# A change to a kernel

A Trainium2 kernel in raw Bass. Each change is traced through the code before it is run; then its result is given, and at the end why.

## The inputs

From the reference program:

~~~python
kernel_name = 'mk_hybrid_d1_jaxref_r8_f259c6'
~~~

The reference program's inputs, by name, type and shape:

~~~text
L0_attn_a_x: float32 [16, 256, 128]
L0_attn_a_head_dim_mask: int32 [128]
L0_attn_a_w_q: float32 [128, 128]
L0_attn_a_w_k: float32 [128, 128]
L0_attn_a_w_v: float32 [128, 128]
L0_attn_a_w_o: float32 [128, 128]
L0_attn_b_attn_W: float32 [128, 384]
L0_attn_b_attn_b: float32 [384]
L0_attn_b_out_W: float32 [128, 128]
L0_attn_b_out_b: float32 [128]
L0_ffn_router_w: float32 [128, 8]
L0_ffn_w1: float32 [8, 128, 512]
L0_ffn_b1: float32 [8, 512]
L0_ffn_w2: float32 [8, 512, 128]
L0_ffn_b2: float32 [8, 128]
L0_ffn_sw1: float32 [128, 512]
L0_ffn_sb1: float32 [512]
L0_ffn_sw2: float32 [512, 128]
L0_ffn_sb2: float32 [128]
~~~

## The kernel

This version passes the check below. Parts that the changes do not touch are left out, as marked.

~~~python
import math
from contextlib import ExitStack
import concourse.bass as bass
from concourse import mybir
ALU = mybir.AluOpType
ACT = mybir.ActivationFunctionType
AX = mybir.AxisListType
F32 = mybir.dt.float32
BF16 = mybir.dt.bfloat16
F32R = mybir.dt.float32r
I32 = mybir.dt.int32
U32 = mybir.dt.uint32
P = 128
SEQS, SEQ, D = 16, 256, 128
T = SEQS * SEQ
NT = T // P
PAIRS = SEQS // 2
E, F = 8, 512
# ... lines 19 to 21 left out
CHUNKS = CAP // P // CH
NCH = E * CHUNKS
PIECES = T // (CH * P)
FRONT = (10, 10)
ITEMS = PIECES + NCH
# ... lines 27 to 40 left out
HEADS, HD = 16, 8
# ... lines 42 to 45 left out
LEAD, SECOND, PLACED = 5, 8, 5
ROOT = 9
ROOT_BITS = float(0x5F3759DF)
LIMITS, GATES = 7, 14
START = 4
# ... lines 51 to 62 left out
def valid(pair):
    return 0 <= pair < PAIRS
# ... lines 65 to 69 left out
def build(nc, x_in, hd_mask, w_q, w_k, w_v, w_o, attn_W, attn_b, out_W, out_b, router_w,
          w1, b1, w2, b2, sw1, sb1, sw2, sb2, out):
    with ExitStack() as ctx:
        def sb(name, shape, dt=F32):
            return ctx.enter_context(nc.sbuf_tensor(name, shape, dt))
        def sem(name):
            return ctx.enter_context(nc.semaphore(name))
# ... lines 77 to 80 left out
        bank = [ctx.enter_context(nc.psum_tensor(f"bank{k}", [P, 512], F32)) for k in range(8)]
        ident = sb("ident", [P, P])
        before = sb("before", [P, P], BF16)
# ... lines 84 to 97 left out
        bias_rows = sb("bias_rows", [38, P]); bias_T = sb("bias_T", [P, 38])
# ... lines 99 to 149 left out
        S = Signals()
        S.const_pool = sem("const_pool")
        S.const_dve = sem("const_dve")
        S.x_head = sem("x_head")
        S.x_second = sem("x_second")
        S.x_tail = sem("x_tail")
        S.w_in = sem("w_in")
        S.wqkv_in = sem("wqkv_in")
        S.w_moe_in = sem("w_moe_in")
        S.bias_in = sem("bias_in")
        S.bias_tr = sem("bias_tr")
        S.bias_set = sem("bias_set")
        S.w_tr = sem("w_tr")
        S.w_trs = sem("w_trs")
        S.wfold_mm = sem("wfold_mm")
        S.wfold = sem("wfold")
        S.zero_set = sem("zero_set")
        S.slots_zeroed = sem("slots_zeroed")
        S.rows_zeroed = sem("rows_zeroed")
        S.bdk_zeroed = sem("bdk_zeroed")
        S.key_mask = sem("key_mask")
        S.key_mask_in = sem("key_mask_in")
        S.query_mask = sem("query_mask")
        S.query_mask_out = sem("query_mask_out")
        S.ln_stats = sem("ln_stats")
        S.ln_mv = sem("ln_mv")
        S.ln_ve = sem("ln_ve")
        S.ln_rstd = sem("ln_rstd")
        S.xn_ready = sem("xn_ready")
        S.xn_tr = sem("xn_tr")
        S.xnT_ready = sem("xnT_ready")
        S.gv_done = sem("gv_done")
        S.gT_ready = sem("gT_ready")
        S.v_ready = sem("v_ready")
        S.scores_done = sem("scores_done")
        S.max_ready = sem("max_ready")
        S.probs_ready = sem("probs_ready")
        S.probs_tr = sem("probs_tr")
        S.pT_ready = sem("pT_ready")
        S.y_done = sem("y_done")
        S.rsum_ready = sem("rsum_ready")
        S.attn_added = sem("attn_added")
        S.ln2_stats = sem("ln2_stats")
        S.ln2_mv = sem("ln2_mv")
        S.ln2_ve = sem("ln2_ve")
        S.ln2_rstd = sem("ln2_rstd")
        S.ln_nb = sem("ln_nb")
        S.ln2_nb = sem("ln2_nb")
        S.ln_nm = sem("ln_nm")
        S.ln2_nm = sem("ln2_nm")
        S.xn2_ready = sem("xn2_ready")
        S.xn2_tr = sem("xn2_tr")
        S.xn2T_ready = sem("xn2T_ready")
        S.logits_done = sem("logits_done")
        S.lead = sem("lead")
        S.exped = sem("exped")
        S.second = sem("second")
        S.counts_done = sem("counts_done")
        S.placed = sem("placed")
        S.limits = sem("limits")
        S.gated = sem("gated")
        S.slots1 = sem("slots1")
        S.slots2_even = sem("slots2_even")
        S.slots2_odd = sem("slots2_odd")
        S.xg_used = sem("xg_used")
        S.root = sem("root")
        S.row_set = sem("row_set")
        S.xT_hi = sem("xT_hi")
        S.xT_ready = sem("xT_ready")
        S.w1_hi = sem("w1_hi")
        S.sw1_split = sem("sw1_split")
        S.w1_split = sem("w1_split")
        S.bias_added = sem("bias_added")
        S.h_done = sem("h_done")
        S.h_ready = sem("h_ready")
        S.yo_done = sem("yo_done")
        S.yo_ready = sem("yo_ready")
        S.w1_in0 = sem("w1_in0")
        S.w1_in1 = sem("w1_in1")
        S.y_in0 = sem("y_in0")
        S.y_in1 = sem("y_in1")
        S.comb = sem("comb")
        S.y_used = sem("y_used")
        S.tail_scaled = sem("tail_scaled")
        S.diag_set = sem("diag_set")
        S.tail_mm = sem("tail_mm")
        S.tail_half_dve = sem("tail_half_dve")
        S.tail_dve = sem("tail_dve")
        S.stored = sem("stored")
        S.wb_in = sem("wb_in")
        S.init_b = sem("init_b")
        S.tb_done = sem("tb_done")
        S.tb_ready = sem("tb_ready")
        S.qk_done = sem("qk_done")
        S.qk32_ready = sem("qk32_ready")
        S.vb_done = sem("vb_done")
        S.vb_ready = sem("vb_ready")
        S.hilo_hi = sem("hilo_hi")
        S.hilo_done = sem("hilo_done")
        S.qks_stored0 = sem("qks_stored0")
        S.qks_stored1 = sem("qks_stored1")
        S.bdk_in0 = sem("bdk_in0")
        S.bdk_in1 = sem("bdk_in1")
        S.qc_in0 = sem("qc_in0")
        S.qc_in1 = sem("qc_in1")
        S.a_done = sem("a_done")
        S.amax_done = sem("amax_done")
        S.negT_done = sem("negT_done")
        S.neg_set = sem("neg_set")
        S.c_done = sem("c_done")
        S.exp_done = sem("exp_done")
        S.aff_done = sem("aff_done")
        S.pv_done = sem("pv_done")
        S.ot_ready = sem("ot_ready")
        S.otr_done = sem("otr_done")
        S.osum_ready = sem("osum_ready")
        S.on_ready = sem("on_ready")
        S.onT_done = sem("onT_done")
        S.onT_ready = sem("onT_ready")
        S.pr_done = sem("pr_done")
        S.xb_added = sem("xb_added")
        S.ob_added = sem("ob_added")
        S.v_set = sem("v_set")
# ... lines 273 to 296 left out
        def _(sp):
# ... lines 298 to 318 left out
            def weights(ge):
                h, e = ge % 2, ge % E
                sm = (S.w1_in0, S.w1_in1)[h]
                if ge >= 2:
                    l, last = (ge - 2) // E, CHUNKS * ((ge - 2) % E) + CHUNKS - 1
                    sp.wait_ge(S.yo_done, item_of_chunk(l, last) + 1)
# ... lines 325 to 420 left out
        def _(pool):
# ... lines 422 to 501 left out
            def dispatch(l, k):
                q, c, j = k // 8, k % 8 // 4, k % 4
                n, t = PAIRS * l + q, 4 * q + j
                if k % 4 == 0:
                    if c == 0:
                        pool.wait_ge(S.placed, PLACED * (n + 1))
# ... lines 508 to 557 left out
            def causal(t, par, g):
                U = 2 * GRP * t + GRP * par + g
                first = pt[:, g % 2, 0:2, :].rearrange("p u (j q) -> p (u j) q", j=2)[:, :, 0:P]
                second = pt[:, g % 2, 2, :].rearrange("p (j q) -> p j q", j=4)
# ... lines 562 to 609 left out
        def _(pe):
# ... lines 611 to 622 left out
            pe.matmul(bank[2][:, P:2 * P], wT[:, 2, :], wo_m[:, :], start=True, stop=True).then_inc(S.wfold_mm, 1)
            RT_, GV_, KK_, SC_, PT_, Y_, R_ = bank[0], bank[1], bank[2], bank[3:5], bank[5], bank[6], bank[7]
# ... lines 625 to 658 left out
            def a_values(n):
                par = n % 2
                pe.wait_ge(S.pT_ready, n + 1)
# ... lines 662 to 668 left out
            def r_transpose(n):
                t = 4 * (n % PAIRS)
                pe.wait_ge(S.xn2_ready, n + 1)
                if n == 0:
                    pe.wait_ge(S.bias_set, 1)
                need(pe, S.lead, LEAD * (n - 1) + 2)
                for j in range(4):
                    m = pe.transpose(R_[:, j * P:(j + 1) * P], xr[:, t + j, 0:D], ident[:, :])
                m.then_inc(S.xn2_tr, 1)
            def r_logits(n):
                t = 4 * (n % PAIRS)
                pe.wait_ge(S.xn2T_ready, n + 1)
                for j in range(4):
                    m = pe.matmul(R_[:, j * E:(j + 1) * E], xnT_all[:, (t + j) * P:(t + j + 1) * P], router[:, :], start=True, stop=True)
                m.then_inc(S.logits_done, 1)
            def counts(n, bk):
                q = n % PAIRS
                pe.wait_ge(S.second, SECOND * (n + 1))
                need(pe, S.placed, PLACED * (n - 1) + 1)
                kk, old, new = counted(bk), acc[:, (n + 1) % 2, :], acc[:, n % 2, :]
                mk = MK[:, 4 * q:4 * q + 4, :].unsqueeze(2).broadcast_to([P, 4, 2, 2 * E])
                pe.matmul(kk.rearrange("p t k e -> p t (k e)"), ones_bf[:, :], base_row[:, :].unsqueeze(1).broadcast_to([P, 4, 32]),
                          start=True, stop=False)
                pe.matmul(kk, before[:, :], mk, start=False, stop=False)
                if q > 0:
                    pe.matmul(kk.rearrange("p t k e -> p (t k) e"), ones_bf[:, :], old.unsqueeze(1).broadcast_to([P, 8, 2 * E]),
                              start=False, stop=False)
                pe.matmul(kk[:, :, 1, 0:E], ones_bf[:, :], new[:, E:2 * E].unsqueeze(1).broadcast_to([P, 4, E]), start=False, stop=False)
                for s in range(1, 4):
                    m = pe.matmul(kk[:, s:4], ones_bf[:, :], mk[:, 0:4 - s], start=False, stop=(s == 3))
                if q == PAIRS - 1:
                    m = pe.matmul(bk[:, 384:400], ones_bf[:, :], new, start=True, stop=True)
                m.then_inc(S.counts_done, 1)
            def attn_a_pair(i):
                n = 2 * i
                if valid(i):
# ... lines 705 to 710 stand in the diff
                    a_values(n)
                if 0 <= n + 3 < SEQS:
                    a_transpose(n + 3)
                if valid(i - 2):
                    counts(i - 2, KK_)
                if valid(i):
                    a_probs_transpose(n + 1)
                if 0 <= n + 2 < SEQS:
# ... lines 719 to 724 stand in the diff
                    r_logits(i - 1)
                if valid(i):
# ... lines 727 to 737 stand in the diff
                if piece_of(l, w) is not None:
                    wt = sw1_hl
                    pe.wait_ge(S.sw1_split, 2)
                else:
                    ge, c = E * l + (w - FRONT[l]) // CHUNKS, w - FRONT[l]
# ... lines 743 to 748 left out
                if w < 2 and l == 0:
                    if w == 0:
                        pe.wait_ge(S.gT_ready, SEQS)
                        pe.wait_ge(S.v_ready, SEQS)
                    else:
                        pe.wait_ge(S.placed, PLACED * (PAIRS - 3) + 1)
                        pe.wait_ge(S.probs_ready, SEQS - 1)
                if w < 2 and l == 1:
                    pe.wait_ge((S.amax_done, S.exp_done)[w], 3 * GRP * SEQS)
# ... lines 758 to 763 left out
            def second_mm(l, w):
                n = ITEMS * l + w
                if piece_of(l, w) is not None:
                    wt = sw2_s
                    pe.wait_ge(S.w_moe_in, 16 * 4)
                else:
                    wt = w2_s[(E * l + (w - FRONT[l]) // CHUNKS) % 2]
                pe.wait_ge(S.h_ready, n + 1)
                need(pe, S.yo_ready, n - 1)
                if w == 0:
                    pe.wait_ge((S.probs_ready, S.ot_ready)[l], SEQS)
                elif w == 1:
                    pe.wait_ge((S.attn_added, S.xb_added)[l], SEQS)
                elif w == 4:
                    pe.wait_ge(S.lead, LEAD * (PAIRS * (l + 1) - 1) + 2)
                for j in range(CH):
                    for f in range(FT):
                        m = pe.matmul(yb(w, l)[:, j * P:(j + 1) * P], hT[:, w % 2, f, j * P:(j + 1) * P], wt[:, f, :],
# ... lines 782 to 801 stand in the diff
                if k == 0:
                    if g == 0:
                        pe.wait_ge((S.qc_in0, S.qc_in1)[par], 64 * t + 64)
                        pe.wait_ge((S.bdk_in0, S.bdk_in1)[par], 16 * 12 * (t + 1))
# ... lines 806 to 818 left out
            def neg_transpose(t, par, g):
# ... lines 820 to 822 left out
                pe.transpose(MB[:, 0:P], negp[:, g % 2, :], ident[:, :]).then_inc(S.negT_done, 1)
# ... lines 824 to 899 left out
            def attn_b_pair(i):
                for h in range(2):
                    for g in range(GRP):
# ... lines 903 to 905 left out
                        if valid(g1[0]):
                            if g == 3 and h == 0 and valid(i - 3):
                                pe.wait_ge(S.placed, PLACED * (PAIRS + i - 3) + 1)
# ... lines 909 to 927 left out
                        if g == 2:
# ... lines 929 to 936 left out
                            if valid(i - 3) and h == 0:
                                pe.wait_ge(S.neg_set, min(2 * GRP * i + g, GRP * SEQS))
                                counts(PAIRS + i - 3, MB)
                        if i == -1 and h == 0 and g == 2:
                            first_mm(0, ITEMS - 1)
                            pe.wait_ge(S.vb_ready, 1)
                            second_mm(0, ITEMS - 2)
                            pe.wait_ge(S.qk32_ready, 1)
                            second_mm(0, ITEMS - 1)
                            pe.wait_ge(S.yo_ready, ITEMS)
                        t, par, gg = shifted_group(i, h, g, -GRP)
                        if g == 3 and valid(t):
                            if valid(i - 2):
                                if h == 0:
                                    pe.wait_ge(S.xn2T_ready, PAIRS + i - 1)
                                else:
                                    pe.wait_ge(S.lead, LEAD * (PAIRS + i - 2) + 2)
                            o_back(t, par)
            def attn_b_end():
# ... lines 956 to 967 left out
                r_transpose(n - 1)
                counts(n - 2, MB)
# ... lines 970 to 973 left out
                r_logits(n - 1)
# ... lines 975 to 977 left out
                first_mm(1, 0)
                first_mm(1, 1)
                second_mm(1, 0)
                counts(n - 1, MB)
                pe.wait_ge(S.on_ready, SEQS)
                r_transpose(n)
                first_mm(1, 2)
                r_logits(n)
                second_mm(1, 1)
# ... lines 987 to 993 stand in the diff
            for i in range(-1, PAIRS):
                attn_b_pair(i)
            attn_b_end()
            moe(1, START, ITEMS)
            second_mm(1, ITEMS - 1)
            pe.wait_ge(S.diag_set, 16)
            pe.wait_ge(S.limits, LIMITS * LAYERS)
            pe.wait_ge(S.xT_ready, ITEMS * LAYERS)
            pe.wait_ge(S.h_ready, ITEMS * LAYERS - 1)
# ... lines 1003 to 1011 left out
        def _(act):
# ... lines 1013 to 1016 left out
            act.dma_start(router[:, :], router_w).then_inc(S.bias_in, 16)
            act.dma_start(bias_rows[0:E * FT, :], b1.rearrange("e (f p) -> (e f) p", p=P)).then_inc(S.bias_in, 16)
            act.dma_start(bias_rows[E * FT:E * FT + FT, :], sb1.rearrange("(f p) -> f p", p=P)).then_inc(S.bias_in, 16)
            qkv_b = attn_b.rearrange("(h c d) -> c h d", c=3, d=8)
            act.dma_start(bias_rows[36:37, :], qkv_b[0:1].rearrange("c h d -> c h d")).then_inc(S.bias_in, 16)
            act.dma_start(bias_rows[37:38, :], qkv_b[1:2].rearrange("c h d -> c h d")).then_inc(S.bias_in, 16)
            act.wait_ge(S.wfold_mm, 1)
            act.activation(m_qk[:, :], bank[2][:, 0:P], ACT.Copy, scale=float(D) ** -0.5)
            act.activation(m_vo[:, :], bank[2][:, P:2 * P], ACT.Copy).then_inc(S.wfold, 1)
            RT_, GV_, SC_, PT_, R_ = bank[0], bank[1], bank[3:5], bank[5], bank[7]
            def xnT_copy(n):
# ... lines 1028 to 1030 left out
                act.activation(xnT[:, n % 2, :], RT_[:, 0:SEQ], ACT.Copy).then_inc(S.xnT_ready, 1)
            def v_copy(n):
                need(act, S.y_done, n - 1)
                act.activation(v_s[:, n % 2, :, :].rearrange("p a d -> p (a d)"), GV_[:, SEQ:2 * SEQ], ACT.Copy).then_inc(S.v_ready, 1)
# ... lines 1035 to 1042 left out
            def g_copy(n):
                act.wait_ge(S.gv_done, n + 1)
                need(act, S.scores_done, n)
                act.activation(gT[:, :], GV_[:, 0:SEQ], ACT.Copy).then_inc(S.gT_ready, 1)
            def p_copy(n):
                act.wait_ge(S.probs_tr, n + 1)
                need(act, S.y_done, n)
                act.activation(pT[:, :, :].rearrange("p a k -> p (a k)"), PT_[:, :], ACT.Copy).then_inc(S.pT_ready, 1)
            def r_copy(n):
                act.wait_ge(S.xn2_tr, n + 1)
                t = 4 * (n % PAIRS)
                act.activation(xnT_all[:, t * P:(t + 4) * P], R_[:, :], ACT.Copy).then_inc(S.xn2T_ready, 1)
            def gate_exps(n):
                q = n % PAIRS
                act.wait_ge(S.lead, LEAD * n + 2)
                act.activation(G[:, 4 * q:4 * q + 4, :], S_[:, :, :], ACT.Exp).then_inc(S.exped, 1)
            def attn_a_pair(i):
# ... lines 1060 to 1062 left out
                if 0 <= n + 2 < SEQS:
                    g_copy(n + 2)
                if 0 <= n + 1 < SEQS:
                    exps(n + 1)
                if 0 <= n + 2 < SEQS:
                    v_copy(n + 2)
                if 0 <= n + 3 < SEQS:
                    xnT_copy(n + 3)
                if valid(i):
# ... lines 1072 to 1077 stand in the diff
                    exps(n + 2)
                if valid(i - 1):
                    gate_exps(i - 1)
                if 0 <= n + 3 < SEQS:
# ... lines 1082 to 1093 stand in the diff
                b0 = E * FT if p is not None else FT * ((w - FRONT[l]) // CHUNKS)
                act.wait_ge(S.h_done, n + 1)
                need(act, S.yo_done, n - 1)
                for f in range(FT):
# ... lines 1098 to 1103 stand in the diff
                act.wait_ge(S.slots2_odd, 256 * (l + 1))
                if l == 0:
                    act.wait_ge(S.slots_zeroed, 16)
                    act.wait_ge(S.rows_zeroed, 16)
                by_block = x_slots[0:CH * P, :].rearrange("(i r) d -> r i d", r=BLK)
                g = NCH * l
# ... lines 1110 to 1124 stand in the diff
                            diagonal(k)
                    if l == 1 and w in TAIL_SCALE:
                        for q in TAIL_SCALE[w]:
                            scale_tail(q)
            def diagonal(k):
                t = 4 * BY_PE + k // 2
                act.wait_ge(S.gated, GATES * LAYERS)
                act.activation(diag(k), ident[:, :], ACT.Copy, scale=gate[:, k % 2, t:t + 1]).then_inc(S.diag_set, 1)
            def scale_tail(q):
                act.wait_ge(y_back[q], 32)
                act.wait_ge(S.gated, GATES * LAYERS)
                for t in range(4 * q, 4 * q + 4):
                    a = act.activation(y_all[:, 1, t, :], y_all[:, 1, t, :], ACT.Copy, scale=gate[:, 1, t:t + 1])
                a.then_inc(S.tail_scaled, 1)
            AB, CB, OB, MB, XB, ZB = bank[0:2], bank[2:4], bank[4], bank[5], bank[6], bank[7]
            def o_copy(t, par):
# ... lines 1141 to 1143 left out
                act.activation(oT[:, 0:2, :].rearrange("p g t -> p (g t)"), OB[:, :], ACT.Copy).then_inc(S.ot_ready, 1)
            def on_copy(t, par):
# ... lines 1146 to 1148 left out
                act.activation(onT[:, :], XB[:, 0:SEQ], ACT.Copy).then_inc(S.onT_ready, 1)
            def first_rows():
                rows = qk_rows[0].rearrange("(g r) a b t -> r g a b t", g=GRP)
                act.wait_ge(S.qks_stored0, 16)
                for k in range(BY_SP, 12):
                    part, j = divmod(k, 4)
                    act.dma_start(bdk[32 * part + HD * j:32 * part + HD * j + HD, 0, :, j, :].bitcast(F32),
                                  rows[HD * j:HD * j + HD, :, part % 2, 1, :]).then_inc(S.bdk_in0, 16)
                for part in range(3):
                    act.dma_start(qc[32 * part:32 * part + 32, 0, :, :].bitcast(F32), rows[:, :, part // 2, 0, :]).then_inc(S.qc_in0, 16)
            def bt_copy(t, par):
# ... lines 1160 to 1162 left out
                act.activation(xnT[:, par, :], ZB[:, 0:SEQ], ACT.Copy).then_inc(S.tb_ready, 1)
            def qk_bias(t, par):
# ... lines 1165 to 1167 left out
                act.activation(qk32[:, 0, :], XB[:, 0:SEQ], ACT.Identity, bias=bq_s[:, 0:1], scale=HD ** -0.5)
                act.activation(qk32[:, 1, :], XB[:, SEQ:2 * SEQ], ACT.Identity, bias=bias_T[:, 37:38]).then_inc(S.qk32_ready, 1)
            def neg_copy(t, par, g):
# ... lines 1171 to 1173 left out
                act.activation(qc[96:P, par, g, P:SEQ], MB[64:96, 0:P], ACT.Copy).then_inc(S.neg_set, 1)
# ... lines 1175 to 1188 left out
            def norms_b(q):
                act.wait_ge(S.ln_nb, q)
                act.wait_ge(S.tb_done, 2 * q)
                for j in range(4):
                    a = act.activation(xn[:, j, :], x[:, 4 * q + j, :], ACT.Identity, bias=nb[:, j:j + 1],
                                       scale=rstd[:, 4 * q + j:4 * q + j + 1])
                a.then_inc(S.xn_ready, 1)
            def norms_r(q):
# ... lines 1197 to 1201 left out
                for j in range(4):
                    a = act.activation(xr[:, 4 * q + j, 0:D], x[:, 4 * q + j, :], ACT.Identity, bias=nb2[:, j:j + 1],
                                       scale=rstd2[:, j:j + 1])
                a.then_inc(S.xn2_ready, 1)
            def attn_b_pair(i):
                for h in range(2):
                    for g in range(GRP):
# ... lines 1209 to 1218 left out
                        if i == -1 and h == 0 and g == 2:
                            silus(0, ITEMS - 1)
                            first_rows()
                        if g == 3 and h == 0 and valid(i - 2):
                            r_copy(PAIRS + i - 2)
# ... lines 1224 to 1231 left out
                        if g == 3 and h == 1 and valid(i - 2):
                            gate_exps(PAIRS + i - 2)
# ... lines 1234 to 1238 left out
            def attn_b_end():
# ... lines 1240 to 1244 left out
                r_copy(n - 1)
                o_copy(t, 1)
                gate_exps(n - 1)
                on_copy(t, 1)
                silus(1, 0)
                silus(1, 1)
                r_copy(n)
# ... lines 1252 to 1258 stand in the diff
            attn_b_end()
            moe(1, START, ITEMS)
        @block.vector
        def _(dve):
            dve.memset(mask_f[:, :], 0.0).then_inc(S.const_dve, 1)
            dve.memset(xg_all[:, :], 0.0).then_inc(S.zero_set, 1)
            SC_, Y_, R_ = bank[3:5], bank[6], bank[7]
# ... lines 1266 to 1293 left out
            def root_of(n, k):
                y, t = root_y[:, 0, :], root_t[:, 0, :]
                if k == 0:
                    dve.wait_ge(S.ln2_mv, n + 1)
                    a = dve.tensor_scalar(ve2[:, :], mv2[:, :, 1], EPS, None, ALU.add)
                else:
                    dve.wait_ge(S.root, ROOT * n + k)
                if k == 1:
                    a = dve.tensor_scalar(y.bitcast(I32), ve2[:, :].bitcast(I32), -0.5, ROOT_BITS, ALU.mult, ALU.add)
                elif k == 2:
                    a = dve.tensor_tensor(t, ve2[:, :], y, ALU.mult)
                elif k == 3:
                    a = dve.tensor_tensor(root_t[:, 1, :], t, y, ALU.mult)
                elif k == 4:
                    a = dve.scalar_tensor_tensor(out=t, in0=root_t[:, 1, :], scalar=-10.0 / 3.0, in1=root_t[:, 1, :], op0=ALU.add, op1=ALU.mult)
                elif k == 5:
                    a = dve.scalar_tensor_tensor(out=root_y[:, 1, :], in0=t, scalar=5.0, in1=y, op0=ALU.add, op1=ALU.mult)
                elif k == 6:
                    a = dve.tensor_tensor(t, ve2[:, :], root_y[:, 1, :], ALU.mult)
                elif k == 7:
                    a = dve.scalar_tensor_tensor(out=root_t[:, 1, :], in0=t, scalar=-0.5 * 0.375 ** 3, in1=root_y[:, 1, :], op0=ALU.mult, op1=ALU.mult)
                elif k == 8:
                    a = dve.scalar_tensor_tensor(out=rstd2[:, :], in0=root_t[:, 1, :], scalar=0.5625, in1=root_y[:, 1, :], op0=ALU.add, op1=ALU.mult)
                a.then_inc(S.root, 1)
            def norm_r(n, j):
                t = 4 * (n % PAIRS) + j
                if j == 0:
                    if n == PAIRS:
                        dve.wait_ge(S.slots1, 512)
                        dve.wait_ge(S.slots2_even, 256)
                        dve.wait_ge(S.slots2_odd, 256)
                    if n < PAIRS:
                        dve.wait_ge(S.root, ROOT * (n + 1))
                    else:
                        dve.wait_ge(S.ln2_rstd, n - PAIRS + 1)
                a = dve.tensor_scalar(xr[:, t, 0:D], x[:, t, :], mv2[:, j, 0:1], rstd2[:, j:j + 1], ALU.subtract, ALU.mult)
                if j == 3:
                    a.then_inc(S.xn2_ready, 1)
# ... lines 1332 to 1335 left out
            def lead(n, k):
                q, done = n % PAIRS, LEAD * n + k
                if k == 0:
                    dve.wait_ge(S.logits_done, n + 1)
                    dve.tensor_reduce(r1[:, :], logits, AX.X, ALU.max).then_inc(S.lead, 1)
                    return
                dve.wait_ge(S.lead, done)
                if k == 1:
                    need(dve, S.exped, n)
                    dve.tensor_tensor(S_[:, :, :], logits, over_e(r1[:, :]), ALU.subtract).then_inc(S.lead, 1)
                elif k == 2:
                    dve.scalar_tensor_tensor(out=t1[:, :, :], in0=S_[:, :, :], scalar=0.0, in1=rev_b, op0=ALU.is_ge, op1=ALU.mult
                                             ).then_inc(S.lead, 1)
                elif k == 3:
                    dve.tensor_reduce(r2[:, :], t1[:, :, :], AX.X, ALU.max).then_inc(S.lead, 1)
                else:
                    dve.tensor_tensor(MK[:, 4 * q:4 * q + 4, E:2 * E], t1[:, :, :], over_e(r2[:, :]), ALU.is_equal).then_inc(S.lead, 1)
            def second(n, k):
                q, done = n % PAIRS, SECOND * n + k
                mk = MK[:, 4 * q:4 * q + 4, :]
                if k == 0:
                    dve.wait_ge(S.exped, n + 1)
                    dve.wait_ge(S.lead, LEAD * (n + 1))
                    dve.scalar_tensor_tensor(out=t2[:, :, :], in0=mk[:, :, E:2 * E], scalar=0.5, in1=G[:, 4 * q:4 * q + 4, :],
                                             op0=ALU.is_lt, op1=ALU.mult).then_inc(S.second, 1)
                    return
                dve.wait_ge(S.second, done)
                if k == 1:
                    dve.tensor_reduce(r3[:, :], t2[:, :, :], AX.X, ALU.max).then_inc(S.second, 1)
                elif k == 2:
                    dve.tensor_tensor(t3[:, :, :], t2[:, :, :], over_e(r3[:, :]), ALU.is_equal).then_inc(S.second, 1)
                elif k == 3:
                    dve.tensor_tensor(t3[:, :, :], t3[:, :, :], rev_b, ALU.mult).then_inc(S.second, 1)
                elif k == 4:
                    dve.tensor_reduce(r4[:, :], t3[:, :, :], AX.X, ALU.max).then_inc(S.second, 1)
                elif k == 5:
                    dve.tensor_tensor(mk[:, :, 0:E], t3[:, :, :], over_e(r4[:, :]), ALU.is_equal).then_inc(S.second, 1)
                elif k == 6:
                    dve.tensor_reduce(cnt[:, :], mk.rearrange("p t e -> p e t"), AX.X, ALU.add).then_inc(S.second, 1)
                else:
                    need(dve, S.counts_done, n)
                    new, old = acc[:, n % 2, :], acc[:, (n + 1) % 2, :]
                    if q == 0:
                        dve.tensor_copy(new, cnt[:, :]).then_inc(S.second, 1)
                    else:
                        dve.tensor_tensor(new, old, cnt[:, :], ALU.add).then_inc(S.second, 1)
            def placed(n, k, bk):
                q, done = n % PAIRS, PLACED * n + k
                rr = RR[:, 4 * q:4 * q + 4, :]
                if k == 0:
                    dve.wait_ge(S.counts_done, n + 1)
                    mk = MK[:, 4 * q:4 * q + 4, :].unsqueeze(2).broadcast_to([P, 4, 2, 2 * E])
                    dve.tensor_tensor(sel[:, :, :, :], mk, counted(bk), ALU.mult).then_inc(S.placed, 1)
                    return
                dve.wait_ge(S.placed, min(done, PLACED * n + 3))
                if k == 1:
                    dve.tensor_reduce(rr.rearrange("p t r -> p (t r)"), sel[:, :, :, :].rearrange("p t k (c e) -> p (t k c) e", c=2),
                                      AX.X, ALU.add).then_inc(S.placed, 1)
                elif k == 2:
                    dve.tensor_scalar(far[:, :, :], rr[:, :, 2:4], float(CAP), FAR, ALU.is_ge, ALU.mult).then_inc(S.placed, 1)
                elif k == 3:
                    dve.scalar_tensor_tensor(out=slot_u[:, 0, 4 * q:4 * q + 4], in0=rr[:, :, 0], scalar=-1.0, in1=far[:, :, 0],
                                             op0=ALU.mult, op1=ALU.add).then_inc(S.placed, 1)
                else:
                    dve.tensor_tensor(slot_u[:, 1, 4 * q:4 * q + 4], rr[:, :, 1], far[:, :, 1], ALU.add).then_inc(S.placed, 1)
# ... lines 1401 to 1465 left out
            def maxes(n):
                par = n % 2
                dve.wait_ge(S.scores_done, n + 1)
                dve.tensor_reduce(negmax[:, par, :], SC_[par][:, :].rearrange("p (q k) -> p q k", q=2), AX.X, ALU.max,
                                  negate=True).then_inc(S.max_ready, 1)
# ... lines 1471 to 1473 left out
            def add_attn(n):
                dve.wait_ge(S.y_done, n + 1)
                dve.wait_ge(S.rsum_ready, n + 1)
                for q in range(2):
                    xs = x[:, 2 * n + q, :]
                    a = dve.scalar_tensor_tensor(out=xs, in0=Y_[:, q * P:(q + 1) * P], scalar=rsum[:, n % 2, q:q + 1], in1=xs,
                                                 op0=ALU.mult, op1=ALU.add)
                a.then_inc(S.attn_added, 1)
            def split_sw1():
                dve.wait_ge(S.w_moe_in, 16 * 4)
                dve.tensor_copy(sw1_hl[:, 0, :], sw1_s[:, :]).then_inc(S.sw1_split, 1)
                dve.wait_ge(S.sw1_split, 1)
                dve.tensor_tensor(sw1_hl[:, 1, :], sw1_s[:, :], sw1_hl[:, 0, :].bitcast(F32), ALU.subtract).then_inc(S.sw1_split, 1)
            def x_split(l, w):
                n, p = ITEMS * l + w, piece_of(l, w)
                need(dve, S.h_done, n - 1)
                if p is not None:
                    dve.wait_ge(S.xn2T_ready, PAIRS * l + p // 2 + 1)
                    src = xnT_all[:, CH * P * p:CH * P * (p + 1)]
                else:
                    c = w - FRONT[l]
                    g = NCH * l + c
                    dve.wait_ge(gat[g % RING], 16 * CHUNK_LOADS * (g // RING + 1))
                    dve.transpose(x_cols[:, c % 2, :], xg[:, g % RING, :, :].rearrange("p i e -> p (i e)")).then_inc(S.xg_used, 1)
                    dve.wait_ge(S.xg_used, g + 1)
                    src = x_cols[:, c % 2, :]
                dve.tensor_copy(xT_hl[:, w % 2, 0, :], src).then_inc(S.xT_hi, 1)
                dve.wait_ge(S.xT_hi, n + 1)
                dve.tensor_tensor(xT_hl[:, w % 2, 1, :], src, xT_hl[:, w % 2, 0, :].bitcast(F32), ALU.subtract).then_inc(S.xT_ready, 1)
            def attn_a_pair(i):
                n = 2 * i
                routed, led = valid(i - 2), valid(i - 1)
# ... lines 1506 to 1528 stand in the diff
                    dve.wait_ge((S.x_head, S.x_second)[i + 2], 16)
                    stats(i + 2, i + 3)
                if i == -1:
                    dve.wait_ge(S.xn_tr, 2)
# ... lines 1533 to 1538 left out
                if 0 <= n + 2 < SEQS:
                    maxes(n + 2)
# ... lines 1541 to 1544 left out
                for j in range(LEAD):
                    if led:
                        lead(i - 1, j)
                    if valid(i + 2) and i >= 0 and j < 4:
                        if j == 0:
                            need(dve, S.xn_tr, 2 * i + 4)
# ... lines 1551 to 1588 stand in the diff
                    dve.tensor_copy(wT[:, :, :].rearrange("p a d -> p (a d)"), bank[1][:, 0:3 * P]).then_inc(S.w_trs, 1)
                    dve.wait_ge(S.w_in, 16 * 2)
                    dve.tensor_copy(mask_f[:, :], mask_i[:, :]).then_inc(S.const_dve, 1)
                    dve.wait_ge(S.const_dve, 2)
# ... lines 1593 to 1595 left out
                attn_a_pair(i)
            def bias_add(l, q):
                xs = x[:, 4 * q:4 * q + 4, :]
                dve.scalar_tensor_tensor(out=xs, in0=sb2_b[:, :].unsqueeze(1).broadcast_to([P, 4, D]),
                                         scalar=SHARED_SCALE, in1=xs, op0=ALU.mult, op1=ALU.add).then_inc(S.bias_added, 1)
            def w1_split(ge):
                h = ge % 2
                dve.wait_ge((S.w1_in0, S.w1_in1)[h], 32 * (ge // 2 + 1))
                if ge >= 2:
                    l, last = (ge - 2) // E, CHUNKS * ((ge - 2) % E) + CHUNKS - 1
                    dve.wait_ge(S.h_done, item_of_chunk(l, last) + 1)
# ... lines 1607 to 1618 left out
            def y_copy(l, w):
                n, p = ITEMS * l + w, piece_of(l, w)
                rows = yb(w, l)[:, 0:CH * P].rearrange("p (a d) -> p a d", a=CH)
                dve.wait_ge(S.yo_done, n + 1)
                if p is not None:
                    dve.wait_ge(S.bias_added, PAIRS * l + p // 2 + 1)
                    xs = x[:, CH * p:CH * p + CH, :]
                    dve.scalar_tensor_tensor(out=xs, in0=rows, scalar=SHARED_SCALE, in1=xs, op0=ALU.mult, op1=ALU.add
                                             ).then_inc(S.yo_ready, 1)
                    return
                c = w - FRONT[l]
                g = NCH * l + c
                need(dve, sca[g % RING], 32 * (g // RING))
                e = c // CHUNKS
# ... lines 1633 to 1663 stand in the diff
                    if l == 0 and w == ITEMS - 3:
                        combine(0, 0)
                        combine(0, 1)
                        stats_b(0)
                    if c % CHUNKS == 3 and 0 <= c < NCH - CHUNKS:
                        w1_split(E * l + c // CHUNKS + 1)
                    if w > 0 and c != -1:
                        y_copy(l, w - 1)
                    if l == 1 and w == ITEMS - 2:
                        tail_add(0)
                        tail_half(2)
                    if l == 1 and w == ITEMS - 1:
# ... lines 1676 to 1680 left out
                    if w < FRONT[l] and w % 2 == 0:
                        bias_add(l, w // 2)
# ... lines 1683 to 1687 left out
                    if c in (21, 26, 31) and 5 + (c - 21) // 5 >= (FRONT[l] + 1) // 2:
                        bias_add(l, 5 + (c - 21) // 5)
                    if 5 <= c < 5 + GATES:
                        gates(l, c - 5)
                    if l == 0 and w == ITEMS - 2:
# ... lines 1693 to 1701 left out
            def tail_add(q):
# ... lines 1703 to 1707 left out
                else:
                    dve.wait_ge(S.yo_ready, ITEMS * LAYERS)
# ... lines 1710 to 1750 left out
            def divide(t, par):
# ... lines 1752 to 1755 left out
                dve.reciprocal(osum[:, :, :].rearrange("p q h -> p (q h)"), o[:, :, HD]).then_inc(S.osum_ready, 1)
# ... lines 1757 to 1773 left out
            def attn_b_pair(i):
                for h in range(2):
                    for g in range(GRP):
# ... lines 1777 to 1790 left out
                        if first:
                            lead(PAIRS + i - 2, 0)
                        if valid(i):
                            max_b(i, h, g, 1)
                        if again and g < 2:
                            second(PAIRS + i - 3, 4 * g + 1)
                        if again and g == 3:
                            placed(PAIRS + i - 3, 2, MB)
                        if first:
                            lead(PAIRS + i - 2, 1)
                        if valid(i):
                            max_b(i, h, g, 2)
                        if again and g < 2:
                            second(PAIRS + i - 3, 4 * g + 2)
                        if again and g == 3:
                            placed(PAIRS + i - 3, 3, MB)
                            placed(PAIRS + i - 3, 4, MB)
                        if first:
                            lead(PAIRS + i - 2, 2)
                        if h == 0 and g in (1, 3) and valid(i + 2):
                            combine(i + 2, g // 2)
                        if again and g < 2:
                            second(PAIRS + i - 3, 4 * g + 3)
# ... lines 1814 to 1817 left out
                        if i == -1 and h == 0 and g == 2:
                            y_copy(0, ITEMS - 2)
                            y_copy(0, ITEMS - 1)
                        if again and g == 2:
                            placed(PAIRS + i - 3, 0, MB)
                        if g == 3 and h == 1 and valid(i - 1):
                            dve.wait_ge(S.xb_added, 2 * i)
                            stats2(i - 1, 0)
                            stats2(i - 1, 1)
                        if first:
                            lead(PAIRS + i - 2, 3)
# ... lines 1829 to 1834 stand in the diff
                    second(n - 2, k)
                divide(t, 0)
                for k in range(3, SECOND):
                    second(n - 2, k)
                for j in range(4):
                    norm_r(n - 1, j)
                x_split(1, 0)
                add_out(t, 0)
                for k in range(PLACED):
                    placed(n - 2, k, MB)
                divide(t, 1)
                for k in range(LEAD):
                    lead(n - 1, k)
                x_split(1, 1)
                add_out(t, 1)
                dve.wait_ge(S.xb_added, SEQS)
# ... lines 1851 to 1853 left out
                for k in range(SECOND):
                    second(n - 1, k)
                for j in range(4):
                    norm_r(n, j)
                x_split(1, 2)
                for k in range(PLACED):
                    placed(n - 1, k, MB)
                bias_add(1, 0)
                y_copy(1, 0)
                for k in range(LEAD):
                    lead(n, k)
                x_split(1, 3)
                for k in range(SECOND):
                    second(n, k)
                bias_add(1, 1)
                y_copy(1, 1)
                x_split(1, 4)
# ... lines 1871 to 1877 stand in the diff
                attn_b_pair(i)
            attn_b_end()
            moe(1, START, ITEMS)
            tail_half(5)
            tail_add(4)
            y_copy(1, ITEMS - 1)
# ... lines 1884 to 1888 left out
def kernel(**inputs):
# ... lines 1890 to 1898 left out
    out = nc.dram_tensor("out_x", (SEQS, SEQ, D), F32, kind="ExternalOutput").ap()
# ... lines 1900 to 1902 left out
~~~

## The check

Each version is built for the chip and then run in the instruction-level simulator with its race detector on. The run must end, and the outputs must be finite and agree with the reference within bounds. A version can fail by a data race, a semaphore race, a deadlock, NaN or inf, wrong values, a read of memory that it has not written, or a refusal by the build. The simulator fills memory that was never written with NaN and refuses most reads of bytes that still belong to an earlier tile. The race detector takes semaphore waits and drains, with what follows from them, as order. Queue order serves between TensorE's matmuls and transposes, except in the row-tile case below; on another engine it does not order a compute instruction's write after an earlier compute instruction's read, whatever the distance. It also counts as data races, when nothing orders them, two engines on one PSUM bank and 32-partition quadrant, reads included; two matmuls from different row tiles of one tiling mode into one bank and quadrant; and two Pool instructions in which different Q7 cores both read or both write the same 16 partitions, the cores being counted from each operand's start partition. A wait on an engine's compute instruction covers its earlier compute instructions. Most reads of SBUF or PSUM bytes last written under another tensor's name are refused, padding included.

## Change 1, to the kernel above

~~~diff
--- before.py
+++ after.py
@@ -705,6 +705,8 @@
                     a_probs_transpose(n)
                 if 0 <= n + 1 < SEQS:
                     a_scores(n + 1)
+                if i == PAIRS - 1:
+                    first_mm(0, 0)
                 if 0 <= n + 2 < SEQS:
                     a_project(n + 2)
                 if valid(i):
@@ -719,6 +721,8 @@
                     a_scores(n + 2)
                 if valid(i - 1):
                     r_transpose(i - 1)
+                if i == PAIRS - 1:
+                    first_mm(0, 1)
                 if 0 <= n + 3 < SEQS:
                     a_project(n + 3)
                 if valid(i - 1):
@@ -727,11 +731,6 @@
                     a_values(n + 1)
                 if 0 <= n + 4 < SEQS:
                     a_transpose(n + 4)
-            for i in range(-2, PAIRS):
-                attn_a_pair(i)
-                if i == -1:
-                    pe.wait_ge(S.bias_in, 16 * 5)
-                    pe.transpose(R_[:, 0:38], bias_rows[:, :], ident[0:38, 0:38]).then_inc(S.bias_tr, 1)
             HB = bank[0:4]
             def first_mm(l, w):
                 n = ITEMS * l + w
@@ -782,20 +781,27 @@
                                       start=(f == 0), stop=(f == FT - 1))
                 m.then_inc(S.yo_done, 1)
             def moe(l, start, upto):
-                last = PAIRS * (l + 1) - 1
                 for w in range(start, upto):
-                    c = w - FRONT[l]
                     first_mm(l, w)
-                    if l == 0 and w == 1:
-                        r_logits(last)
                     if w > 0:
                         second_mm(l, w - 1)
-                    if l == 0 and w == 0:
-                        pe.wait_ge(S.pT_ready, SEQS)
-                        counts(last - 1, bank[5])
-                        r_transpose(last)
-                    elif l == 0 and w == 2:
-                        counts(last, bank[5])
+            def attn_a_end():
+                last = PAIRS - 1
+                second_mm(0, 0)
+                first_mm(0, 2)
+                pe.wait_ge(S.pT_ready, SEQS)
+                counts(last - 1, bank[5])
+                r_transpose(last)
+                second_mm(0, 1)
+                r_logits(last)
+                first_mm(0, 3)
+                second_mm(0, 2)
+                counts(last, bank[5])
+            for i in range(-2, PAIRS):
+                attn_a_pair(i)
+                if i == -1:
+                    pe.wait_ge(S.bias_in, 16 * 5)
+                    pe.transpose(R_[:, 0:38], bias_rows[:, :], ident[0:38, 0:38]).then_inc(S.bias_tr, 1)
             AB, CB, OB, MB, XB, ZB = bank[0:2], bank[2:4], bank[4], bank[5], bank[6], bank[7]
             def pass1(t, par, g, k):
                 U = 2 * GRP * t + GRP * par + g
@@ -987,7 +993,8 @@
                 first_mm(1, 3)
                 second_mm(1, 2)
                 counts(n, MB)
-            moe(0, 0, ITEMS - 1)
+            attn_a_end()
+            moe(0, START, ITEMS - 1)
             keep_busy(8)
             pe.wait_ge(S.yo_ready, ITEMS - 2)
             pe.wait_ge(S.init_b, 1)
@@ -1072,6 +1079,8 @@
                     p_copy(n + 1)
                 if valid(i - 1):
                     r_copy(i - 1)
+                if i == PAIRS - 1:
+                    silus(0, 0)
                 if 0 <= n + 3 < SEQS:
                     g_copy(n + 3)
                 if 0 <= n + 2 < SEQS:
@@ -1082,12 +1091,6 @@
                     v_copy(n + 3)
                 if 0 <= n + 4 < SEQS:
                     xnT_copy(n + 4)
-            for i in range(-2, PAIRS):
-                attn_a_pair(i)
-                if i == -1:
-                    act.wait_ge(S.bias_tr, 1)
-                    act.activation(bias_T[:, :], R_[:, 0:38], ACT.Copy).then_inc(S.bias_set, 1)
-            act.activation(bq_s[:, :], bias_T[:, 36:37], ACT.Copy, scale=HD ** -0.5)
             HB = bank[0:4]
             def silus(l, w):
                 n, p = ITEMS * l + w, piece_of(l, w)
@@ -1098,6 +1101,12 @@
                     a = act.activation(hT[:, w % 2, f, :], HB[2 * (w % 2) + f // 2][:, (f % 2) * 256:(f % 2) * 256 + 256],
                                        ACT.Silu, bias=bias_T[:, b0 + f:b0 + f + 1])
                 a.then_inc(S.h_ready, 1)
+            for i in range(-2, PAIRS):
+                attn_a_pair(i)
+                if i == -1:
+                    act.wait_ge(S.bias_tr, 1)
+                    act.activation(bias_T[:, :], R_[:, 0:38], ACT.Copy).then_inc(S.bias_set, 1)
+            act.activation(bq_s[:, :], bias_T[:, 36:37], ACT.Copy, scale=HD ** -0.5)
             def first_chunk(l):
                 act.wait_ge(S.slots1, 512 * (l + 1))
                 act.wait_ge(S.slots2_even, 256 * (l + 1))
@@ -1110,15 +1119,10 @@
                 for b in range(BY_SP_FIRST, D // BLK):
                     act.dma_start(xg[BLK * b:BLK * b + BLK, g % RING, :, :], by_block[:, :, BLK * b:BLK * b + BLK]).then_inc(gat[g % RING], 16)
             def moe(l, start, upto):
-                last = PAIRS * (l + 1) - 1
                 for w in range(start, upto):
                     if w == FRONT[l]:
                         first_chunk(l)
                     silus(l, w)
-                    if l == 0 and w == 0:
-                        r_copy(last)
-                    elif l == 0 and w == 1:
-                        gate_exps(last)
                     c = w - FRONT[l] - 24
                     if l == 1 and 0 <= c < 8:
                         for k in range(2 * c, 2 * c + 2):
@@ -1252,7 +1256,12 @@
                 gate_exps(n)
                 silus(1, 2)
                 silus(1, 3)
-            moe(0, 0, ITEMS - 1)
+            silus(0, 1)
+            r_copy(PAIRS - 1)
+            silus(0, 2)
+            gate_exps(PAIRS - 1)
+            silus(0, 3)
+            moe(0, START, ITEMS - 1)
             act.wait_ge(S.init_b, 1)
             for i in range(-1, PAIRS):
                 attn_b_pair(i)
@@ -1506,23 +1515,22 @@
                 if valid(i):
                     inverse_sums(n)
                 if led:
-                    root_of(i - 1, 2)
-                if 0 <= n + 1 < SEQS:
-                    maxes(n + 1)
-                if led:
-                    root_of(i - 1, 3)
+                    root_of(i - 1, 6)
                 if valid(i):
                     add_attn(n)
                 if led:
-                    root_of(i - 1, 4)
-                for j in range(PLACED):
+                    root_of(i - 1, 7)
+                if routed:
+                    placed(i - 2, 0, bank[2])
+                if led:
+                    root_of(i - 1, 8)
+                for j in range(1, PLACED):
                     if routed:
                         placed(i - 2, j, bank[2])
-                    if led and j < 4:
-                        root_of(i - 1, 5 + j)
-                if led:
-                    for j in range(4):
-                        norm_r(i - 1, j)
+                    if led:
+                        norm_r(i - 1, j - 1)
+                if i == PAIRS - 1:
+                    x_split(0, 1)
                 if i == 0:
                     stats(4, 5)
                 if i < 0:
@@ -1551,38 +1559,34 @@
                         norm(i + 2, i + 3, j)
                 if i == -1:
                     stats(3, 4)
+                if valid(i):
+                    add_attn(n + 1)
                 if led:
                     second(i - 1, 0)
-                    second(i - 1, 1)
                 if valid(i):
                     stats2(i, 0)
                 if led:
-                    second(i - 1, 2)
-                    second(i - 1, 3)
-                if i == PAIRS - 2:
-                    split_sw1()
-                if i == PAIRS - 1:
-                    x_split(0, 0)
-                    x_split(0, 1)
-                if valid(i):
-                    add_attn(n + 1)
-                if led:
-                    second(i - 1, 4)
+                    second(i - 1, 1)
                 if valid(i):
                     dve.wait_ge(S.attn_added, n + 2)
                     stats2(i, 1)
                 if led:
-                    second(i - 1, 5)
+                    second(i - 1, 2)
+                if 0 <= n + 3 < SEQS:
+                    maxes(n + 3)
                 if valid(i):
                     stats2_end(i)
-                if led:
-                    second(i - 1, 6)
+                for j in range(3, SECOND):
+                    if led:
+                        second(i - 1, j)
+                    if valid(i):
+                        root_of(i, j - 3)
+                if i == PAIRS - 3:
+                    split_sw1()
+                if i == PAIRS - 2:
+                    x_split(0, 0)
                 if valid(i):
-                    root_of(i, 0)
-                if led:
-                    second(i - 1, 7)
-                if valid(i):
-                    root_of(i, 1)
+                    root_of(i, 5)
             for i in range(-2, PAIRS):
                 if i == -1:
                     dve.wait_ge(S.w_tr, 1)
@@ -1633,31 +1637,14 @@
                 dve.tensor_tensor(yo[:, g % RING, :, :], rows, b2_b[:, e:e + 1, :].broadcast_to([P, CH, D]), ALU.add
                                   ).then_inc(S.yo_ready, 1)
             def moe(l, start, upto):
-                last = PAIRS * (l + 1) - 1
                 for w in range(start, upto):
                     c = w - FRONT[l]
-                    if l == 0 and w == 0:
-                        for k in range(2, ROOT):
-                            root_of(last, k)
-                        for j in range(4):
-                            norm_r(last, j)
                     if c == -1:
                         y_copy(l, w - 1)
-                    if w + 1 < ITEMS and not (l == 0 and w == 0):
+                    if w + 1 < ITEMS:
                         x_split(l, w + 1)
                         if 0 <= c + 1 < NCH:
                             rows_of(l, c + 1)
-                    if l == 0 and w == 1:
-                        for k in range(PLACED):
-                            placed(last - 1, k, bank[5])
-                        for k in range(LEAD):
-                            lead(last, k)
-                    elif l == 0 and w == 2:
-                        for k in range(SECOND):
-                            second(last, k)
-                    elif l == 0 and w == 3:
-                        for k in range(PLACED):
-                            placed(last, k, bank[5])
                     if l == 1 and w == ITEMS - 2:
                         tail_half(0)
                         tail_half(1)
@@ -1829,6 +1816,28 @@
                             lead(PAIRS + i - 2, 4)
                         if g == 3 and h == 1 and valid(i - 1):
                             stats2_end(PAIRS + i - 1)
+            def attn_a_end():
+                last = PAIRS - 1
+                for k in range(6, ROOT):
+                    root_of(last, k)
+                for j in range(4):
+                    norm_r(last, j)
+                x_split(0, 2)
+                for k in range(PLACED):
+                    placed(last - 1, k, bank[5])
+                bias_add(0, 0)
+                y_copy(0, 0)
+                for k in range(LEAD):
+                    lead(last, k)
+                x_split(0, 3)
+                for k in range(SECOND):
+                    second(last, k)
+                y_copy(0, 1)
+                bias_add(0, 1)
+                x_split(0, 4)
+                for k in range(PLACED):
+                    placed(last, k, bank[5])
+                y_copy(0, 2)
             def attn_b_end():
                 t, n = PAIRS - 1, 2 * PAIRS - 1
                 for k in range(3):
@@ -1871,7 +1880,8 @@
                 for k in range(PLACED):
                     placed(n, k, MB)
                 y_copy(1, 2)
-            moe(0, 0, ITEMS - 1)
+            attn_a_end()
+            moe(0, START, ITEMS - 1)
             dve.wait_ge(S.wb_in, 16 * WB_LOADS)
             dve.wait_ge(S.init_b, 1)
             for i in range(-1, PAIRS):
~~~

### Trace

1. Hunks in order.
- PE `attn_a_pair`: at `i == 7` adds `first_mm(0, 0)` after `a_scores(15)` (banks 0, 1) and `first_mm(0, 1)` after `r_transpose(6)` (banks 2, 3). The PE pair loop moves below the definitions.
- PE `moe` loses its `l == 0` parts. `attn_a_end` takes `second_mm` of items 0 to 2 and `first_mm` of items 2 and 3, plus `counts(6)`, `r_transpose(7)`, `r_logits(7)`, `counts(7)` on banks 5 and 7.
- PE, ACT and DVE start `moe(0, ...)` at `START` = 4.
- ACT: `silus(0, 0)` goes in pair 7; `silus(0, 1..3)`, `r_copy(7)`, `gate_exps(7)` follow the loop.
- DVE pair: `root_of` steps are redistributed, `maxes(n+1)` becomes `maxes(n+3)` one pair earlier, `add_attn(n+1)` moves up, `norm_r` interleaves with `placed`, and `split_sw1`, `x_split(0,0)`, `x_split(0,1)` move.
- DVE `moe` loses its `l == 0` parts at `w` 0 to 3; a new `attn_a_end` holds them, `root_of` from k = 6.

2. Names. `first_mm`, `silus`, `second_mm` and `HB` are closure names, and the moved loops now stand after those definitions. On DVE, `x_split` and `split_sw1` are defined before the loop; the new uses of `bias_add` and `y_copy` are only in `attn_a_end`, called late. No name is unbound.

3. Does `maxes(n + 3)` cover all odd sequences, and can it stall? It runs for i = -1..6, giving 1, 3, ..., 15; `maxes(n + 2)` gives 0, 2, ..., 14. At i = -1, `maxes(1)` waits `scores_done` 2, from PE pair 0: `a_probs_transpose(0)`, `a_scores(1)`. That needs `exps(0)`, which needs `maxes(0)`, earlier in the same DVE pair, and `g_copy(1)` from ACT pair -1. PE's bias transpose in between waits only on DMA loads. At i = 6, `maxes(15)` needs `a_scores(15)` in PE pair 7. Before it PE needs `r_transpose(5)` (`norm_r(5,3)`, earlier in DVE pair 6), `r_logits(5)`, `a_values(13)`, and `exps(14)` (from `maxes(14)`, earlier). DVE also passes `add_attn(13)` and `second(5,0..2)` first; these need `a_values(13)` and `gate_exps(5)`, both upstream of pair 7. No cycle appears.

4. Can `maxes(n+3)` overwrite `negmax[:, par]` while `exps(n+1)` reads it? The rewrite waits on `scores_done` for n+3, and those scores refill the bank that `exps(n+1)` reads. The wait inside `a_scores` is left out, but the bank reuse is the same as before and does not depend on where DVE issues the maxes.

5. Roots. In pair i, j = 3..7 issues k = 0..4 for `root_of(i, .)`, then k = 5; pair i+1 issues 6, 7, 8. For n = 7 the last three are `range(6, ROOT)` in `attn_a_end`. All nine increments stay in order. k = 0 waits `ln2_mv` i+1, after `stats2_end(i)`. It rewrites `ve2`, last read by `root_of(i-1, 6)`; `norm_r(i-1, 0)` already waited `ROOT * i`, which covers that. `root_t[:, 1]` at k = 3 is covered alike. `rstd2` for i-1 is written at k = 8, before `norm_r(i-1, 0)`, which waits 9i.

6. Does `stats2_end(i)` overwrite `mv2` under `norm_r(i-1)`? `lead(i-1, 0)` waits `logits_done` i, which follows `r_logits(i-1)`, `r_copy`, `r_transpose(i-1)` and its wait on `xn2_ready` i. The reads are complete.

7. `add_attn(n+1)` before `second(i-1, 0)`: it needs `y_done` n+2 from `a_values(n+1)`, last in the PE pair after `r_logits(i-1)`. PE gets there without `second(i-1, .)`: `counts(i-2)` needs `second` only up to 8(i-1), from the previous pair. Its `rsum_ready` n+2 comes from lines not shown, yet none of the printed lines between the new place and the old one could give it, so it stands earlier. `stats2(i, 1)` still follows `dve.wait_ge(S.attn_added, n + 2)`.

8. `first_mm(0, 0)` in pair 7. `x_split(0, 0)` ran in DVE pair 6 with `xn2T_ready` ≥ 1; `split_sw1` ran in pair 5. Are banks 0 and 1 free? The lines `pe.wait_ge(S.gT_ready, SEQS)` and `v_ready` cover both readers of bank 1; ACT's `xnT_copy(15)` precedes `g_copy(15)`, so bank 0 is read out. ACT pair 6 issues `g_copy(15)` and `v_copy(15)`, the latter needing `y_done` 14 = `a_values(13)`. No dependence on pair 7.

9. `first_mm(0, 1)`: banks 2 and 3. Bank 2 held `counts(5)`; the wait is `PLACED * 5 + 1` = 26, exactly after `placed(5, 0)`. Bank 3 is even scores; `probs_ready` 15 follows `exps(14)`, itself after `maxes(14)`. DVE reaches `x_split(0, 1)` after `placed(5, .)` and `norm_r(6, .)`: `counts(5)` precedes `first_mm(0, 1)` on PE, and `add_attn(14)` needs `a_values(14)`, also earlier. `lead(6, 0)` waits for `r_logits(6)` but comes after `x_split(0, 1)`. The pair resolves.

10. ACT pair 7: `silus(0, 0)` follows `r_copy(6)` and waits `h_done` 1. `gate_exps(6)` then needs `lead(6, 1)`, reached once PE has passed `first_mm(0, 1)`, which does not need `silus`. `bias_T` was ordered through `bias_set`, awaited by PE at `r_transpose(0)`, ahead of `h_done`.

11. The end phase against the three queues. PE: second 0 (`h_ready` 1, `probs_ready` 16 frees its bank), first 2 (`x_split(0, 2)`, which needs `h_done` 1), `counts(6)` (`second` 56 from pair 7, `pT_ready` 16 frees bank 5), `r_transpose(7)` (`lead` 32, `xn2_ready` 8), second 1 (`h_ready` 2, `attn_added` 16), `r_logits(7)` (`r_copy(7)`, behind `silus(0, 1)` only), first 3, second 2, `counts(7)`.
DVE: `placed(6)` needs `counts(6)`; `y_copy(0, 0)` needs second 0; `lead(7)` needs logits 8; `x_split(0, 3)` feeds first 3; `second(7)` needs `gate_exps(7)`, behind `silus(0, 2)`, which needs first 2 and second 0; `y_copy(0, 1)` needs second 1; `x_split(0, 4)` needs `h_done` 3; `placed(7)` needs `counts(7)`, which needs `second` 64 and `placed` 31. Second 2 needs `yo_ready` 1, already given. Every wait points back.

12. Is bank 5 hit by second 2 while `placed(6, 0)` reads it? `yb` is not shown. In the before version `second_mm(0, 2)` came after `counts(7, bank[5])` with no wait on `placed(7, 0)`, so bank 5 there would have raced; item 2 therefore uses another bank, and items 0, 1 and 3 likely do too. Item 4 needs `yo_ready` 3 from `y_copy(0, 2)`, after `placed(7, .)`, and the `lead` 37 wait.

13. `bias_add` and increments. q = 0 precedes `y_copy(0, 0)`, q = 1 precedes `y_copy(0, 2)`; `moe` at w = 4 gives q = 2. `bias_add(0, 1)` rewrites `x[:, 4:8]`, last read in `norm_r(1)`; `x_split(0, 2)` waited `xn2T_ready` 2, after those reads. `y_copy(0, 3)` comes from w = 4, `x_split(0, 5)` too. No item is lost or doubled, and every counter keeps its old producers.

14. PSUM bank × quadrant rule: the Trainium skill makes overlapping engines on one bank an error even at disjoint columns. Steps 8, 9, 11 and 12 close banks 0 to 7 by whole-bank waits.

15. Weighing. No fault was found. The riskiest new access is `first_mm(0, 1)` into banks 2 and 3 while routing of pair 5 is still in hand; `pe.wait_ge(S.placed, PLACED * (PAIRS - 3) + 1)` with `probs_ready` at 15 closes it. The residue is in unseen lines (`a_scores`, `exps`, `stats2`). The forecast is a pass.

Verdict before the run: it passes the check (chance of passing: 85 in 100).

### Result

The version passed the check. It also gave the right result on a Trainium2 chip.

## Why change 1 passed

A near version deadlocked:

~~~text
DeadlockException: Deadlock detected!
simulate(): machine quiescent with 14 timeline(s) still parked — deadlock:
  Core 0: DVE waits for PE, PE waits for DVE.
  Core 0: DVE is stuck at I-11066 (TensorReduce, kernel.py:1349): logits_done (Sem152) is 6 and must be >= 7. PE I-2724 (Matmult, kernel.py:682) would add 1, but comes 16 instructions after I-2707, where PE is stuck; 9 more instructions would add to it.
  Core 0: PE is stuck at I-2707 (EventSemaphore, just before kernel.py:760): xT_ready (Sem167) is 1 and must be >= 2.
~~~

From that version to this one:

~~~diff
--- before.py
+++ after.py
@@ -1530,4 +1530,6 @@
                     if led:
                         norm_r(i - 1, j - 1)
+                if i == PAIRS - 1:
+                    x_split(0, 1)
                 if i == 0:
                     stats(4, 5)
@@ -1584,6 +1586,4 @@
                 if i == PAIRS - 2:
                     x_split(0, 0)
-                if i == PAIRS - 1:
-                    x_split(0, 1)
                 if valid(i):
                     root_of(i, 5)
~~~

The easiest place to break is pair 7, where PE issues `first_mm(0, 1)` ahead of `r_logits(6)`. That item needs `xT_ready` at 2, which only `x_split(0, 1)` on DVE supplies. DVE in the same pair issues `lead(6, 0)`, which waits `dve.wait_ge(S.logits_done, n + 1)`, that is 7, and only `r_logits(6)` makes it 7. Both queues are in order, so `x_split(0, 1)` must stand before `lead(6, 0)`. Here it does: `if i == PAIRS - 1:` / `x_split(0, 1)` comes right after the `placed`/`norm_r` loop. What DVE needs by then, `counts(5)` and `a_values(14)`, PE has issued before `first_mm(0, 1)`.

The near version differs only in putting that call after the `x_split(0, 0)` lines, near the end of the pair and before `root_of(i, 5)`, behind `lead(6, 0)`. Its message gives both halves: DVE stuck at a `TensorReduce` with `logits_done` 6 of 7, PE stuck with `xT_ready` 1 of 2, and the PE increment that would help comes 16 instructions after I-2707. The wait on `logits_done` is printed in `lead`; the wait on `xT_ready` stands in left-out lines of `first_mm`, and the message shows it and the cycle. The passing version also gave the right result on the chip.

The trace in hindsight. The forecast was right. Step 9 decided it: "`lead(6, 0)` waits for `r_logits(6)` but comes after `x_split(0, 1)`" is exactly the order that the near version breaks. One detail of step 7 is false: `a_values(n + 1)` is not last in the PE pair, since `a_transpose(n + 4)` follows it up to pair 5; nothing in the step rests on that. Recounted values stand: `placed` 26 and 31, `lead` 32 and 37, `second` 56 and 64. Step 15 names the PSUM side of `first_mm(0, 1)` as the riskiest; the near run shows the queue-order side breaking, which step 9 had closed.

Steps 4, 7 and 12 rest on left-out lines: `a_scores`, the source of `rsum_ready`, and `yb`, whose banks step 12 infers from the earlier version. Step 14 inherits that. The pass settles these doubts for the check.

To carry over. When a consumer is hoisted ahead of another instruction on one in-order queue, check that its producer on the other queue also stands ahead of every wait on that overtaken instruction; here `x_split(0, 1)` had to precede `lead(6, 0)` once `first_mm(0, 1)` preceded `r_logits(6)`.
